# A change to a kernel

A Trainium2 kernel in Tile for eight cores. Each change is traced through the code before it is run; then its result is given, and at the end why.

## The inputs

From the reference program:

~~~python
kernel_name = 'mk_xattn_ffn_d1_seqx_r4_ad2f57'
~~~

The reference program's inputs, by name, type and shape, before any split over the cores:

~~~text
x: bfloat16 [4, 512, 512]
ctx_2048: bfloat16 [4, 512, 512]
L0_xattn_Wq: bfloat16 [512, 512]
L0_xattn_bq: bfloat16 [512]
L0_xattn_Wkv: bfloat16 [512, 1024]
L0_xattn_bkv: bfloat16 [1024]
L0_xattn_Wp: bfloat16 [512, 512]
L0_xattn_bp: bfloat16 [512]
L0_ffn_router_w: bfloat16 [32, 512]
L0_ffn_expert_bias: bfloat16 [32]
L0_ffn_gate_w: bfloat16 [32, 256, 512]
L0_ffn_up_w: bfloat16 [32, 256, 512]
L0_ffn_down_w: bfloat16 [32, 512, 256]
L0_ffn_shared_gate_w: bfloat16 [256, 512]
L0_ffn_shared_up_w: bfloat16 [256, 512]
L0_ffn_shared_down_w: bfloat16 [512, 256]
~~~

## The kernel

This version passes the check below.

~~~python
import numpy as np
import concourse.bass as bass
from concourse import mybir
from concourse.kernels.custom_comms.mesh import (
    tile_mesh_allgather_device,
    tile_mesh_alltoall_device,
    tile_mesh_reducescatter_device,
)
BF = mybir.dt.bfloat16
F16 = mybir.dt.float16
F32 = mybir.dt.float32
I8 = mybir.dt.int8
I32 = mybir.dt.int32
U32 = mybir.dt.uint32
AF = mybir.ActivationFunctionType
ALU = mybir.AluOpType
AX = mybir.AxisListType
ET = mybir.EngineType
GROUPS = [list(range(8))]
CAPS = [3, 3, 2, 2]
STARTS = [0, 3, 6, 8]
NT = 10
LN255 = float(np.log(255.0))
def input_shard_spec():
    tok = (("core_a", "core_b"), "hbm", None)
    ex = (("core_a", "core_b", "hbm"), None, None)
    return {
        "x": tok,
        "ctx_2048": tok,
        "L0_ffn_gate_w": ex,
        "L0_ffn_up_w": ex,
        "L0_ffn_down_w": ex,
    }
def kernel(tc, ins, outs):
    nc = tc.nc
    V, S, G, T, Y = nc.vector, nc.scalar, nc.gpsimd, nc.tensor, nc.sync
    out = outs[0]
    hds = [nc.dram_tensor(f"hn_all{t}", [1025, 512], F16) for t in range(2)]
    pds = [nc.dram_tensor(f"moe_part{t}", [1024 + 384, 512], BF) for t in range(2)]
    pools = []
    def pool(name, space="sb", **kw):
        cm = tc.sbuf_pool(name=name, bufs=1, **kw) if space == "sb" else tc.psum_pool(name=name, bufs=1, **kw)
        return cm
    with pool("const") as cp, pool("main") as mp, pool("wts") as wp, pool("p1") as p1:
        id32 = cp.tile([128, 128], F32, name="id32")
        id16 = cp.tile([128, 128], F16, name="id16")
        idbf = cp.tile([128, 128], BF, name="idbf")
        eye = np.eye(128)
        d_id32 = nc.inline_tensor(eye.astype(np.float32), name="c_id32")
        d_id16 = nc.inline_tensor(eye.astype(np.float16), name="c_id16")
        tab = np.zeros((128, 128 * 3), np.float16)
        tab[:, :128] = np.arange(128)[None, :]
        tab[:, 128:256] = np.triu(np.ones((128, 128)), 1)
        tab[:, 256:384] = 1.0
        d_tab = nc.inline_tensor(tab, name="c_tab")
        t32 = np.zeros((128, 160), np.float32)
        for st_, ca_ in zip(STARTS, CAPS):
            for a in range(ca_):
                t32[:, st_ + a] = 1024 + 128 * a + np.arange(128)
        t32[:, 16:20] = np.array(STARTS) * 128
        t32[:, 20:24] = np.array(CAPS) * 128
        t32[:, 24:28] = np.arange(4)
        t32[:, 28:32] = 3 - np.arange(4)
        t32[:, 32] = np.arange(128)
        t32[:, 40:40 + NT] = np.arange(NT)
        t32[:, 64:96] = np.tile(np.arange(8), 4)
        for d in range(32):
            t32[d, 96 + d] = 1.0
            t32[32 + d, 96 + d] = 1.0
        t32[64, 128] = 1.0
        t32[96, 128] = 1.0
        d_t32 = nc.inline_tensor(t32, name="c_t32")
        tabs = cp.tile([128, 384], F16, name="tabs")
        t32s = cp.tile([128, 160], F32, name="t32s")
        S.preload_act_table_set("natural_log_exp_and_others")
        xs = mp.tile([128, 2, 512], BF, name="xs")
        cs = mp.tile([128, 2, 512], BF, name="cs")
        wq = mp.tile([128, 4, 512], BF, name="wq")
        wkv = mp.tile([128, 4, 1024], BF, name="wkv")
        wpj = mp.tile([128, 4, 512], BF, name="wpj")
        brow = mp.tile([1, 2048], BF, name="brow")
        Y.dma_start(out=cs[:], in_=ins["ctx_2048"][0].rearrange("(t p) d -> p t d", p=128))
        S.dma_start(out=id16[:], in_=d_id16[:, :])
        wkvv = ins["L0_xattn_Wkv"][:, :].rearrange("(c p) n -> p c n", p=128)
        Y.dma_start(out=wkv[:, :, 0:512], in_=wkvv[:, :, 0:512])
        S.dma_start(out=xs[:], in_=ins["x"][0].rearrange("(t p) d -> p t d", p=128))
        Y.dma_start(out=wq[:], in_=ins["L0_xattn_Wq"][:, :].rearrange("(c p) n -> p c n", p=128))
        S.dma_start(out=brow[0:1, 512:1536], in_=ins["L0_xattn_bkv"][:].unsqueeze(0))
        Y.dma_start(out=brow[0:1, 0:512], in_=ins["L0_xattn_bq"][:].unsqueeze(0))
        Y.dma_start(out=wkv[:, :, 512:1024], in_=wkvv[:, :, 512:1024])
        Y.dma_start(out=id32[:], in_=d_id32[:, :])
        Y.dma_start(out=t32s[:], in_=d_t32[:, :])
        Y.dma_start(out=tabs[:], in_=d_tab[:, :])
        V.tensor_copy(idbf[:], id16[:])
        iota = tabs[:, 0:128]
        upper = tabs[:, 128:256]
        ones16 = tabs[:, 256:384]
        fold = t32s[:, 96:129]
        onesbf = cp.tile([1, 128], BF, name="onesbf")
        V.memset(onesbf[:], 1.0)
        ones32 = cp.tile([128, 128], F32, name="ones32")
        V.memset(ones32[:], 1.0)
        eps = cp.tile([128, 1], F32, name="eps")
        V.memset(eps[:], 1e-5)
        krow = mp.tile([128, 2, 16, 64], F16, name="krow")
        qrow = mp.tile([128, 2, 2, 8, 64], F16, name="qrow")
        KA = [mp.tile([128, 2048], F16, name=f"KA{h}") for h in range(2)]
        QS = mp.tile([128, 2, 2, 1024], F16, name="QS")
        v16 = mp.tile([128, 16, 64], F16, name="v16")
        corr = [mp.tile([128, 1], F32, name=f"corr{h}") for h in range(2)]
        ot = [mp.tile([128, 8, 64], F16, name=f"ot{t}") for t in range(2)]
        orx = [mp.tile([128, 8, 64], F16, name=f"orx{t}") for t in range(2)]
        G.memset(krow[:].rearrange("p h k d -> p (h k d)").bitcast(F32), 0.0)
        G.memset(krow[:, :, :, 32:34].rearrange("p h k d -> p (h k) d"), 1.0)
        G.memset(qrow[:].rearrange("p h t r d -> p (h t r d)").bitcast(F32), 0.0)
        for h in range(2):
            V.memset(corr[h][:], 0.0)
        wgu = wp.tile([128, 5, 4, 512], BF, name="wgu")
        wd = wp.tile([128, 5, 2, 512], BF, name="wd")
        rwT = wp.tile([128, 4, 32], F32, name="rwT")
        ebias = wp.tile([128, 32], F32, name="ebias")
        zero = wp.tile([128, 2048], BF, name="zero")
        with pool("p1ps", "ps") as pp:
            def quantize(ps, fac, dst):
                amax = p1.tile([128, 16], F32, name="amax", bufs=2)
                inv = p1.tile([128, 16], F32, name="inv", bufs=2)
                qi = p1.tile([128, 16, 32], I8, name="qi", bufs=2)
                pv = ps[:].rearrange("p (h d) -> p h d", d=32)
                V.tensor_reduce(out=amax[:], in_=pv, op=ALU.max, axis=AX.X, apply_absolute_value=True)
                V.tensor_scalar(out=amax[:], in0=amax[:], scalar1=fac / 127.0, scalar2=1e-8, op0=ALU.mult, op1=ALU.max)
                V.reciprocal(inv[:], amax[:])
                if fac != 1.0:
                    V.tensor_scalar(out=inv[:], in0=inv[:], scalar1=fac, scalar2=None, op0=ALU.mult)
                V.tensor_tensor(out=qi[:], in0=pv, in1=inv[:].unsqueeze(2).broadcast_to([128, 16, 32]), op=ALU.mult)
                G.tensor_tensor(out=dst.rearrange("p s (h d) -> p s h d", d=32), in0=qi[:].rearrange("p (s h) d -> p s h d", h=2),
                                in1=amax[:].rearrange("p (s h) -> p s h", h=2).unsqueeze(3).broadcast_to([128, 8, 2, 32]), op=ALU.mult)
            def project(srcT, t, w, w0, b0):
                ps = pp.tile([128, 512], F32, name="proj", bufs=3)
                for c in range(4):
                    T.matmul(ps[:], srcT[:, c, t * 128:(t + 1) * 128], w[:, c, w0:w0 + 512], start=(c == 0), stop=False)
                T.matmul(ps[:], onesbf[0:1, :], brow[0:1, b0:b0 + 512], start=False, stop=True)
                return ps
            warm = p1.tile([128, 512], F16, name="warm")
            V.memset(warm[:], 0.0)
            wps = pp.tile([128, 512], F32, name="vps", bufs=1)
            for _ in range(14):
                T.matmul(wps[:], warm[:, 0:128], warm[:], start=True, stop=True)
            cT = p1.tile([128, 4, 256], BF, name="cT")
            ct_ps = pp.tile([128, 4, 2, 128], BF, name="trb", bufs=2)
            for t in range(2):
                for c in range(4):
                    T.transpose(ct_ps[:, c, t, :], cs[:, t, c * 128:(c + 1) * 128], idbf[:])
            V.tensor_copy(cT[:], ct_ps[:].rearrange("p c t q -> p c (t q)"))
            mv = p1.tile([128, 2, 2], F32, name="mv")
            for t in range(2):
                st = p1.tile([128, 6], F32, name="st", bufs=2)
                V.bn_stats(st[:], xs[:, t, :])
                V.bn_aggr(mv[:, t, :], st[:])
            lnv = p1.tile([128, 2], F32, name="lnv")
            rstd = p1.tile([128, 2], F32, name="rstd")
            S.activation(lnv[:], mv[:, :, 1], AF.Ln, bias=eps[:, 0:1])
            S.activation(rstd[:], lnv[:], AF.Exp, scale=-0.5)
            xh = p1.tile([128, 2, 512], F16, name="xh")
            for t in range(2):
                V.tensor_scalar(out=xh[:, t, :], in0=xs[:, t, :], scalar1=mv[:, t, 0:1], scalar2=rstd[:, t:t + 1],
                                op0=ALU.subtract, op1=ALU.mult)
            xT = p1.tile([128, 4, 256], F16, name="xT")
            xt_ps = pp.tile([128, 4, 2, 128], F16, name="trb", bufs=2)
            for t in range(2):
                for c in range(4):
                    T.transpose(xt_ps[:, c, t, :], xh[:, t, c * 128:(c + 1) * 128], id16[:])
            S.copy(xT[:], xt_ps[:].rearrange("p c t q -> p c (t q)"))
            send = {n: p1.tile([128, 8, 2, 64], F16, name=f"{n}send") for n in "kqv"}
            recv = {n: p1.tile([128, 8, 2, 64], F16, name=f"{n}recv") for n in "kqv"}
            def exchange(n):
                tile_mesh_alltoall_device(tc, recv[n][:].rearrange("p r t d -> p r (t d)"),
                                          send[n][:].rearrange("p r t d -> p r (t d)"), replica_groups=GROUPS)
            for t in range(2):
                quantize(project(cT, t, wkv, 0, 512), 1.0, send["k"][:, :, t, :])
            exchange("k")
            for t in range(2):
                quantize(project(xT, t, wq, 0, 0), float(1.0 / np.sqrt(np.float32(32.0))), send["q"][:, :, t, :])
            exchange("q")
            for t in range(2):
                ps = project(cT, t, wkv, 512, 1024)
                S.copy(send["v"][:, :, t, :], ps[:].rearrange("p (s d) -> p s d", d=64))
            exchange("v")
            def transposed(dst, rows, eng):
                ps = pp.tile([128, 8, 128], F16, name="trb", bufs=2)
                for i in range(8):
                    for u in range(2):
                        T.transpose(ps[64 * u:64 * u + 64, i, :], rows[:, i, :], id16[:], tile_position=(0, 64 * u))
                (S.copy if eng else V.tensor_copy)(dst, ps[:].rearrange("p a b -> p (a b)"))
            for h in range(2):
                src = recv["k"][:, :, :, h * 32:(h + 1) * 32].rearrange("p r t d -> p (r t) d")
                if h:
                    G.tensor_copy(krow[:, h, :, 0:32], src)
                else:
                    S.copy(krow[:, h, :, 0:32], src)
                for half in range(2):
                    transposed(KA[h][:, half * 1024:(half + 1) * 1024], krow[:, h, half * 8:half * 8 + 8], half)
            for t in range(2):
                for h in range(2):
                    src = recv["q"][:, :, t, h * 32:(h + 1) * 32]
                    if h == 0:
                        V.tensor_copy(qrow[:, h, t, :, 0:32], src)
                    else:
                        G.tensor_copy(qrow[:, h, t, :, 0:32], src)
                    transposed(QS[:, h, t, :], qrow[:, h, t], 1)
        def value_units(ptile):
            vr = recv["v"]
            vv = vr[:].rearrange("p r t d -> p (r t) d")
            va = p1.tile([128, 64], F32, name="va")
            V.tensor_reduce(out=va[:], in_=vr[:].rearrange("p r t d -> p d (r t)"), op=ALU.max, axis=AX.X, apply_absolute_value=True)
            yield 2
            vt_ps = ptile([128, 512], F32)
            T.transpose(vt_ps[0:64, 0:128], va[:], id32[:])
            vs = p1.tile([64, 2], F32, name="vs")
            V.tensor_reduce(out=vs[:, 0:1], in_=vt_ps[0:64, 0:128], op=ALU.max, axis=AX.X)
            V.tensor_scalar(out=vs[:, 0:1], in0=vs[:, 0:1], scalar1=1.0 / 127.0, scalar2=1e-8, op0=ALU.mult, op1=ALU.max)
            V.reciprocal(vs[:, 1:2], vs[:, 0:1])
            dg = p1.tile([64, 2, 64], F32, name="dg")
            for i in range(2):
                G.tensor_scalar(out=dg[:, i, :], in0=id32[0:64, 0:64], scalar1=vs[:, i:i + 1], scalar2=1.0, op0=ALU.mult, op1=ALU.mult)
            yield 4
            vb_ps = ptile([128, 512], F32)
            T.matmul(vb_ps[:, 0:128], ones32[0:64, :], dg[:].rearrange("p a b -> p (a b)"), start=True, stop=True)
            vbc = p1.tile([128, 2, 64], F32, name="vbc")
            S.copy(vbc[:].rearrange("p a b -> p (a b)"), vb_ps[:, 0:128])
            vi = p1.tile([128, 16, 64], I8, name="vi")
            G.tensor_tensor(out=vi[:], in0=vv, in1=vbc[:, 1:2, :].broadcast_to([128, 16, 64]), op=ALU.mult)
            G.tensor_tensor(out=v16[:], in0=vi[:], in1=vbc[:, 0:1, :].broadcast_to([128, 16, 64]), op=ALU.mult)
            yield 6
            c_ps = ptile([128, 512], F32)
            for h in range(2):
                for k in range(16):
                    T.matmul(c_ps[0:32, h:h + 1], v16[:, k, h * 32:(h + 1) * 32], ones16[:, 0:1], start=(k == 0), stop=(k == 15))
                S.mul(corr[h][0:32, :], c_ps[0:32, h:h + 1], -1024.0)
        def weight_units(ptile):
            raws = {}
            def load(n):
                e, m = units[n]
                raw = p1.tile([128, 1024], BF, name="raw", bufs=5)
                if m < 2:
                    if e < 4:
                        src = ins["L0_ffn_gate_w" if m == 0 else "L0_ffn_up_w"][e]
                    else:
                        src = ins["L0_ffn_shared_gate_w" if m == 0 else "L0_ffn_shared_up_w"][:, :]
                    rv = raw[:].rearrange("p (k d) -> p k d", k=2)
                    Y.dma_start(out=rv, in_=src.rearrange("(k p) d -> p k d", p=128))
                else:
                    src = ins["L0_ffn_down_w"][e] if e < 4 else ins["L0_ffn_shared_down_w"][:, :]
                    rv = raw[:].rearrange("p (c i) -> p c i", c=4)
                    Y.dma_start(out=rv, in_=src.rearrange("(c p) i -> p c i", p=128))
                raws[n] = rv
            units = [(e, m) for e in (4, 0, 1, 2, 3) for m in range(3)]
            for n in range(5):
                load(n)
            rw = p1.tile([32, 512], BF, name="rw")
            Y.dma_start(out=rw[:], in_=ins["L0_ffn_router_w"][:, :])
            ebb = p1.tile([128, 32], BF, name="ebb")
            Y.dma_start(out=ebb[:], in_=ins["L0_ffn_expert_bias"][:].partition_broadcast(128))
            Y.dma_start(out=wpj[:], in_=ins["L0_xattn_Wp"][:, :].rearrange("(c p) n -> p c n", p=128))
            Y.dma_start(out=brow[0:1, 1536:2048], in_=ins["L0_xattn_bp"][:].unsqueeze(0))
            for n, (e, m) in enumerate(units):
                rv = raws.pop(n)
                if m < 2:
                    ps = ptile([128, 4, 2, 128], BF)
                    for c in range(4):
                        for k in range(2):
                            T.transpose(ps[:, c, k, :], rv[:, k, c * 128:(c + 1) * 128], idbf[:])
                    S.copy(wgu[:, e, :, m * 256:(m + 1) * 256], ps[:].rearrange("p c k i -> p c (k i)"))
                else:
                    ps = ptile([128, 2, 4, 128], BF)
                    for k in range(2):
                        for c in range(4):
                            T.transpose(ps[:, k, c, :], rv[:, c, k * 128:(k + 1) * 128], idbf[:])
                    S.copy(wd[:, e, :, :], ps[:].rearrange("p k c i -> p k (c i)"))
                if n + 5 < 15:
                    load(n + 5)
                yield 1
            ps = ptile([128, 4, 2, 128], BF)
            for c in range(4):
                T.transpose(ps[:, c, 0, 0:32], rw[:, c * 128:(c + 1) * 128], idbf[0:32, 0:32])
            S.copy(rwT[:], ps[:, :, 0, 0:32])
            G.tensor_copy(ebias[:], ebb[:])
        x1 = mp.tile([128, 2, 512], F32, name="x1")
        hT16 = mp.tile([128, 2, 4, 128], F16, name="hT16")
        wl = [mp.tile([128, 8, 4], F32, name=f"wl{t}") for t in range(2)]
        idxg = [mp.tile([128, NT], U32, name=f"idxg{t}") for t in range(2)]
        idxs = [mp.tile([128, NT], U32, name=f"idxs{t}") for t in range(2)]
        wsl = [mp.tile([128, NT], F32, name=f"wsl{t}") for t in range(2)]
        eri = [mp.tile([1, 4], I32, name=f"eri{t}") for t in range(2)]
        def zero_fill(t):
            Y.dma_start(out=hds[t][1024:1025, :], in_=zero[0:1, 0:512].bitcast(F16))
            pdv = pds[t][:, :].rearrange("(a p) d -> p a d", p=128)
            for i, n in ((0, 4), (4, 4), (8, 3)):
                Y.dma_start(out=pdv[:, i:i + n, :], in_=zero[:, 0:512 * n].rearrange("p (a d) -> p a d", d=512))
        def token_stage(t, p3, ptile):
            ops = ptile([128, 4, 128], F16)
            for c in range(4):
                T.transpose(ops[:, c, :], orx[t][:, 2 * c:2 * c + 2, :], id16[:])
            oT = p3.tile([128, 4, 128], F16, name="oT")
            S.copy(oT[:], ops[:])
            yield 2
            ps = ptile([128, 512], F32)
            for c in range(4):
                T.matmul(ps[:], oT[:, c, :], wpj[:, c, :], start=(c == 0), stop=False)
            T.matmul(ps[:], onesbf[0:1, :], brow[0:1, 1536:2048], start=False, stop=True)
            V.tensor_tensor(out=x1[:, t, :], in0=ps[:], in1=xs[:, t, :], op=ALU.add)
            st = p3.tile([128, 6], F32, name="st")
            mv = p3.tile([128, 2], F32, name="mv")
            V.bn_stats(st[:], x1[:, t, :])
            V.bn_aggr(mv[:], st[:])
            rs = p3.tile([128, 1], F32, name="rs")
            S.activation(rs[:], mv[:, 1:2], AF.Ln, bias=eps[:, 0:1])
            S.activation(rs[:], rs[:], AF.Exp, scale=-0.5)
            hn = p3.tile([128, 512], F32, name="hn")
            V.tensor_scalar(out=hn[:], in0=x1[:, t, :], scalar1=mv[:, 0:1], scalar2=rs[:, 0:1], op0=ALU.subtract, op1=ALU.mult)
            hn16 = p3.tile([128, 512], F16, name="hn16")
            yield 6
            hps = ptile([128, 4, 128], F32)
            for c in range(4):
                T.transpose(hps[:, c, :], hn[:, c * 128:(c + 1) * 128], id32[:])
            hT32 = p3.tile([128, 4, 128], F32, name="hT32")
            V.tensor_copy(hT32[:], hps[:])
            G.tensor_copy(hn16[:], hn[:])
            G.tensor_copy(hT16[:, t, :, :], hT32[:])
            yield 3
            lps = ptile([128, 512], F32)
            for c in range(4):
                T.matmul(lps[:, 0:32], hT32[:, c, :], rwT[:, c, :], start=(c == 0), stop=(c == 3))
            lg = p3.tile([128, 32], F32, name="lg")
            na_ = p3.tile([128, 32], F32, name="na_")
            sc = p3.tile([128, 32], F32, name="sc")
            sb = p3.tile([128, 32], F32, name="sb")
            V.tensor_copy(lg[:], lps[:, 0:32])
            V.scalar_tensor_tensor(out=na_[:], in0=lg[:], scalar=-1.0, in1=lg[:], op0=ALU.mult, op1=ALU.min)
            S.activation(na_[:], na_[:], AF.Exp)
            S.activation(na_[:], na_[:], AF.Ln, bias=1.0)
            V.scalar_tensor_tensor(out=sc[:], in0=lg[:], scalar=0.0, in1=na_[:], op0=ALU.max, op1=ALU.add)
            V.tensor_scalar(out=sc[:], in0=sc[:], scalar1=1e-19, scalar2=None, op0=ALU.max)
            S.activation(sc[:], sc[:], AF.Ln)
            S.activation(sc[:], sc[:], AF.Exp, scale=0.5)
            V.tensor_tensor(out=sb[:], in0=sc[:], in1=ebias[:], op=ALU.add)
            m8 = p3.tile([128, 8], F32, name="m8")
            V.max(m8[:], sb[:])
            V.scalar_tensor_tensor(out=sc[:], in0=sb[:], scalar=m8[:, 3:4], in1=sc[:], op0=ALU.is_ge, op1=ALU.mult)
            sm = p3.tile([128, 1], F32, name="sm")
            V.tensor_reduce(out=sm[:], in_=sc[:], op=ALU.add, axis=AX.X)
            V.tensor_scalar(out=sm[:], in0=sm[:], scalar1=1e-20, scalar2=None, op0=ALU.add)
            V.reciprocal(sm[:], sm[:])
            wsend = p3.tile([128, 8, 4], F32, name="wsend")
            V.tensor_scalar(out=wsend[:].rearrange("p a b -> p (a b)"), in0=sc[:], scalar1=sm[:, 0:1], scalar2=None, op0=ALU.mult)
            tile_mesh_alltoall_device(tc, wl[t][:], wsend[:], replica_groups=GROUPS)
            tile_mesh_allgather_device(tc, hds[t][0:1024, :].rearrange("(r p) d -> r p d", p=128), hn16[:],
                                       "R p d -> S R p d", replica_groups=GROUPS)
        def slot_lists(t, p4, ptile):
            msk = p4.tile([128, 4, 8], F32, name="msk")
            wle = p4.tile([128, 4, 8], F32, name="wle")
            V.tensor_copy(wle[:], wl[t][:].rearrange("p j e -> p e j"))
            V.tensor_scalar(out=msk[:], in0=wle[:], scalar1=0.0, scalar2=None, op0=ALU.is_gt)
            rc16 = p4.tile([128, 4], F16, name="rc16")
            with nc.allow_low_precision(reason="counts up to 8 are exact"):
                V.tensor_reduce(out=rc16[:], in_=msk[:], op=ALU.add, axis=AX.X)
            yield 3
            cps = ptile([128, 512], F32)
            T.matmul(cps[:, 0:4], upper, rc16[:], start=True, stop=True)
            T.matmul(cps[:, 4:8], ones16, rc16[:], start=True, stop=True)
            bt = p4.tile([128, 8], F32, name="bt")
            V.tensor_copy(bt[:], cps[:, 0:8])
            pos = p4.tile([128, 4, 8], F32, name="pos")
            for e in range(4):
                V.tensor_tensor_scan(out=pos[:, e, :], data0=ones32[:, 0:8], data1=msk[:, e, :], initial=bt[:, e:e + 1], op0=ALU.mult, op1=ALU.add)
            tt = p4.tile([128, 4], F32, name="tt")
            V.scalar_tensor_tensor(out=tt[:], in0=bt[:, 4:8], scalar=4.0, in1=t32s[:, 28:32], op0=ALU.mult, op1=ALU.add)
            gt = p4.tile([128, 4, 4], F32, name="gt")
            V.tensor_tensor(out=gt[:], in0=tt[:].unsqueeze(1).broadcast_to([128, 4, 4]), in1=tt[:].unsqueeze(2).broadcast_to([128, 4, 4]), op=ALU.is_gt)
            rk = p4.tile([128, 4], F32, name="rk")
            V.tensor_reduce(out=rk[:], in_=gt[:], op=ALU.add, axis=AX.X)
            eq = p4.tile([128, 4, 4], F32, name="eq")
            V.tensor_tensor(out=eq[:], in0=rk[:].unsqueeze(2).broadcast_to([128, 4, 4]), in1=t32s[:, 24:28].unsqueeze(1).broadcast_to([128, 4, 4]), op=ALU.is_equal)
            sel = p4.tile([128, 3, 4, 4], F32, name="sel")
            V.tensor_tensor(out=sel[:, 0], in0=eq[:], in1=t32s[:, 16:20].unsqueeze(1).broadcast_to([128, 4, 4]), op=ALU.mult)
            V.tensor_tensor(out=sel[:, 1], in0=eq[:], in1=t32s[:, 20:24].unsqueeze(1).broadcast_to([128, 4, 4]), op=ALU.mult)
            V.tensor_tensor(out=sel[:, 2], in0=eq[:].rearrange("p e r -> p r e"), in1=t32s[:, 24:28].unsqueeze(1).broadcast_to([128, 4, 4]), op=ALU.mult)
            sc3 = p4.tile([128, 3, 4], F32, name="sc3")
            V.tensor_reduce(out=sc3[:], in_=sel[:], op=ALU.add, axis=AX.X)
            V.tensor_copy(eri[t][:], sc3[0:1, 2, :])
            ok = p4.tile([128, 4, 8], F32, name="ok")
            V.tensor_tensor(out=ok[:], in0=pos[:], in1=sc3[:, 1, :].unsqueeze(2).broadcast_to([128, 4, 8]), op=ALU.is_le)
            V.tensor_tensor(out=ok[:], in0=ok[:], in1=msk[:], op=ALU.mult)
            V.tensor_tensor(out=pos[:], in0=pos[:], in1=sc3[:, 0, :].unsqueeze(2).broadcast_to([128, 4, 8]), op=ALU.add)
            V.tensor_tensor(out=pos[:], in0=pos[:], in1=ok[:], op=ALU.mult)
            V.tensor_scalar(out=pos[:], in0=pos[:], scalar1=-1.0, scalar2=None, op0=ALU.add)
            ai = p4.tile([128, 32], I32, name="ai")
            af = p4.tile([128, 32], F32, name="af")
            bfr = p4.tile([128, 32], F32, name="bfr")
            posf = pos[:].rearrange("p e j -> p (e j)")
            V.tensor_scalar(out=ai[:], in0=posf, scalar1=1.0 / 128.0, scalar2=0.5 / 128.0 - 0.5, op0=ALU.mult, op1=ALU.add)
            V.tensor_copy(af[:], ai[:])
            V.scalar_tensor_tensor(out=bfr[:], in0=af[:], scalar=-128.0, in1=posf, op0=ALU.mult, op1=ALU.add)
            vals = p4.tile([128, 4, 32, NT], F16, name="vals")
            V.tensor_tensor(out=vals[:, 0], in0=af[:].unsqueeze(2).broadcast_to([128, 32, NT]),
                            in1=t32s[:, 40:40 + NT].unsqueeze(1).broadcast_to([128, 32, NT]), op=ALU.is_equal)
            V.tensor_scalar(out=vals[:, 1], in0=vals[:, 0], scalar1=t32s[:, 32:33], scalar2=None, op0=ALU.mult)
            V.tensor_tensor(out=vals[:, 2], in0=vals[:, 0], in1=t32s[:, 64:96].unsqueeze(2).broadcast_to([128, 32, NT]), op=ALU.mult)
            V.tensor_tensor(out=vals[:, 3], in0=vals[:, 0], in1=wle[:].rearrange("p e j -> p (e j)").unsqueeze(2).broadcast_to([128, 32, NT]), op=ALU.mult)
            yield 16
            lps = ptile([128, 4, NT], F32)
            for i in range(32):
                oh = p4.tile([128, 128], F16, name="oh", bufs=8)
                V.tensor_scalar(out=oh[:], in0=iota, scalar1=bfr[:, i:i + 1], scalar2=None, op0=ALU.is_equal)
                T.matmul(lps[:], oh[:], vals[:, :, i, :], start=(i == 0), stop=(i == 31))
            lst = p4.tile([128, 4, NT], F32, name="lst")
            V.tensor_copy(lst[:], lps[:])
            idf = p4.tile([128, NT], F32, name="idf")
            du = p4.tile([128, NT], F32, name="du")
            V.scalar_tensor_tensor(out=idf[:], in0=lst[:, 2], scalar=128.0, in1=lst[:, 1], op0=ALU.mult, op1=ALU.add)
            V.tensor_scalar(out=du[:], in0=lst[:, 0], scalar1=-1.0, scalar2=-1.0, op0=ALU.add, op1=ALU.mult)
            V.tensor_tensor(out=du[:], in0=du[:], in1=t32s[:, 0:NT], op=ALU.mult)
            V.tensor_tensor(out=idf[:], in0=du[:], in1=idf[:], op=ALU.add)
            V.tensor_copy(idxs[t][:], idf[:])
            V.tensor_scalar(out=idxg[t][:], in0=idf[:], scalar1=1024.0, scalar2=None, op0=ALU.min)
            V.tensor_copy(wsl[t][:], lst[:, 3])
        with pool("at") as ap, pool("atps", "ps", reuse_waits="tile") as pp:
            order = [(h, t, g) for t in range(2) for h in range(2) for g in range(2)]
            def small(shape, dt):
                return pp.tile(shape, dt, name="ST", bufs=3)
            def q_augmented(i):
                h, t, g = order[i]
                ps = small([128, 4, 128], F16)
                for qt in range(4):
                    for u in range(2):
                        T.transpose(ps[64 * u:64 * u + 64, qt, :], qrow[:, h, t, 4 * g + qt], id16[:], tile_position=(0, 64 * u))
                dst = ap.tile([128, 512], F16, name="qa", bufs=2)
                V.tensor_copy(dst[:], ps[:].rearrange("p a b -> p (a b)"))
                return dst
            qa_t, pm_t, er = {}, {}, {}
            def score_piece(p):
                i, q = divmod(p, 8)
                h, t, g = order[i]
                qt, pc = divmod(q, 2)
                if q == 0:
                    pm_t[i] = ap.tile([128, 4, 2], F32, name="pm", bufs=2)
                k0 = 2 * pc
                ps = pp.tile([128, 2, 512], F32, name="S", bufs=2)
                for j in range(2):
                    row = 64 * j
                    T.matmul(ps[:, j, :], QS[row:row + 64, h, t, g * 512 + qt * 128:g * 512 + (qt + 1) * 128],
                             KA[h][row:row + 64, (k0 + j) * 512:(k0 + j + 1) * 512], start=True, stop=True, tile_position=(row, 0))
                V.tensor_reduce(out=pm_t[i][:, qt, pc:pc + 1], in_=ps[:].rearrange("p a b -> p (a b)"), op=ALU.max, axis=AX.X)
                if q == 7:
                    nm = ap.tile([128, 4], F32, name="nm", bufs=2)
                    V.tensor_reduce(out=nm[:], in_=pm_t[i][:], op=ALU.max, axis=AX.X, negate=True)
                    hi = qrow[:, h, t, 4 * g:4 * g + 4, 32]
                    lo = qrow[:, h, t, 4 * g:4 * g + 4, 33]
                    V.tensor_scalar(out=hi, in0=nm[:], scalar1=LN255, scalar2=None, op0=ALU.add)
                    V.scalar_tensor_tensor(out=lo, in0=nm[:], scalar=LN255, in1=hi, op0=ALU.add, op1=ALU.subtract)
            acc_t = {}
            def exp_step(i, kp):
                h, t, g = order[i]
                sts = [pp.tile([128, 512], F32, name="ST", bufs=3) for _ in range(2)]
                for j in (1, 0):
                    kt = 2 * kp + j
                    T.matmul(sts[j][:], KA[h][64 * j:64 * j + 64, kt * 128:(kt + 1) * 128], qa_t[i][64 * j:64 * j + 64, :],
                             start=True, stop=True, tile_position=(64 * j, 0))
                e = ap.tile([128, 2, 512], F16, name="e", bufs=7)
                r = ap.tile([128, 2, 512], F16, name="r", bufs=7)
                for j in range(2):
                    S.activation(e[:, j, :], sts[j][:], AF.Exp)
                G.tensor_scalar(out=r[:].rearrange("p a b -> p (a b)"), in0=e[:].rearrange("p a b -> p (a b)"),
                                scalar1=1024.0, scalar2=1.0, op0=ALU.add, op1=ALU.mult)
                er[(i, kp)] = (e, r)
            def av_step(i, kp):
                h, t, g = order[i]
                if kp == 0:
                    acc_t[i] = pp.tile([128, 512], F32, name="acc", bufs=1)
                acc = acc_t[i]
                e, r = er.pop((i, kp))
                for j in range(2):
                    T.matmul(acc[32 * j:32 * j + 32, :], v16[:, 2 * kp + j, h * 32:(h + 1) * 32], r[:, j, :], start=(kp == 0), stop=(kp == 7),
                             tile_position=(0, 32 * j))
                    T.matmul(acc[64 + 32 * j:96 + 32 * j, :], ones16[:, 0:32], e[:, j, :], start=(kp == 0), stop=(kp == 7),
                             tile_position=(0, 64 + 32 * j))
                if kp == 7:
                    av = ap.tile([128, 512], F32, name="av", bufs=2)
                    S.activation(av[:], acc[:], AF.Identity, bias=corr[h][:, 0:1])
                    av_t[i] = av
            av_t = {}
            def finish(i):
                    h, t, g = order[i]
                    av = av_t.pop(i)
                    fo_ = small([128, 4, 64], F32)
                    for qt in range(4):
                        T.matmul(fo_[:, qt, 0:33], av[:, qt * 128:(qt + 1) * 128], fold, start=True, stop=True)
                    rz = ap.tile([128, 4], F32, name="rz", bufs=2)
                    V.reciprocal(rz[:], fo_[:, :, 32])
                    V.tensor_tensor(out=ot[t][:, 4 * g:4 * g + 4, h * 32:(h + 1) * 32], in0=fo_[:, :, 0:32],
                                    in1=rz[:].unsqueeze(2).broadcast_to([128, 4, 32]), op=ALU.mult)
                    if i in (3, 7):
                        tile_mesh_alltoall_device(tc, orx[i // 4][:], ot[i // 4][:], replica_groups=GROUPS)
            LEAD = 6
            tasks = []
            def add(at, *gens):
                tasks.append([at, [x for x in gens]])
            def run(step):
                for tk in tasks:
                    while tk[1] and tk[0] <= step:
                        try:
                            tk[0] += next(tk[1][0]) or 0
                        except StopIteration:
                            tk[1].pop(0)
            def zeroing():
                tc.keep_in_program_order(G.memset(zero[:].bitcast(F32), 0.0))
                zero_fill(0)
                zero_fill(1)
                yield 0
            add(-8 - LEAD, value_units(small))
            add(-8 - LEAD, weight_units(small))
            add(8, zeroing())
            add(42, token_stage(0, ap, small))
            with tc.manual_schedule(engines={ET.PE}):
                for g_ in range(-8 - LEAD, 64 + 7):
                    p = g_ + 8 + LEAD
                    if p < 64:
                        score_piece(p)
                    if p % 8 == 4 and 8 < p < 72:
                        qa_t[(p - 8) // 8] = q_augmented((p - 8) // 8)
                    if 0 <= g_ < 64:
                        exp_step(g_ // 8, g_ % 8)
                    if g_ >= 5 and g_ % 2 == 1 and g_ - 4 < 64:
                        for k in (g_ - 5, g_ - 4):
                            av_step(k // 8, k % 8)
                    if g_ % 8 == 6 and g_ > 8:
                        finish(g_ // 8 - 1)
                    run(g_)
                run(1000)
        with pool("p5", reuse_waits="tile") as p5, pool("p5ps", "ps", reuse_waits="tile") as pp:
            def misc(shape, dt):
                return pp.tile(shape, dt, name="misc", bufs=2)
            def ffn(xT, wi, y_out):
                gu = pp.tile([128, 512], F32, name="gu", bufs=2)
                for c in range(4):
                    rhs = wgu[:, wi, c, :] if isinstance(wi, int) else wgu[:, bass.ds(wi, 1), c, :]
                    T.matmul(gu[:], xT[:, c, :], rhs, start=(c == 0), stop=(c == 3))
                cl = p5.tile([128, 512], BF, name="cl", bufs=3)
                V.tensor_scalar(out=cl[:], in0=gu[:], scalar1=7.0, scalar2=-7.0, op0=ALU.min, op1=ALU.max)
                ex = p5.tile([128, 256], F32, name="ex", bufs=3)
                S.activation(ex[:], cl[:, 0:256], AF.Exp, scale=-1.0)
                gu_ = p5.tile([128, 256], F32, name="gu_", bufs=3)
                G.tensor_tensor(out=gu_[:], in0=cl[:, 0:256], in1=cl[:, 256:512], op=ALU.mult)
                V.tensor_scalar(out=ex[:], in0=ex[:], scalar1=1.0, scalar2=None, op0=ALU.add)
                V.reciprocal(ex[:], ex[:])
                hh = p5.tile([128, 256], BF, name="hh", bufs=3)
                V.tensor_tensor(out=hh[:], in0=ex[:], in1=gu_[:], op=ALU.mult)
                hp = pp.tile([128, 2, 128], BF, name="hp", bufs=1)
                for k in range(2):
                    T.transpose(hp[:, k, :], hh[:, k * 128:(k + 1) * 128], idbf[:])
                hT = p5.tile([128, 2, 128], BF, name="hT", bufs=3)
                V.tensor_copy(hT[:], hp[:])
                yp = pp.tile([128, 512], F32, name="yp", bufs=2)
                for k in range(2):
                    rhs = wd[:, wi, k, :] if isinstance(wi, int) else wd[:, bass.ds(wi, 1), k, :]
                    T.matmul(yp[:], hT[:, k, :], rhs, start=(k == 0), stop=(k == 1))
                y_out(yp)
            def gathers(t):
                res = []
                for a in range(NT):
                    xg = p5.tile([128, 512], F16, name=f"xg{a}", bufs=2)
                    G.indirect_dma_start(out=xg[:], out_offset=None, in_=hds[t][:, :],
                                         in_offset=bass.IndirectOffsetOnAxis(ap=idxg[t][:, a:a + 1], axis=0))
                    res.append(xg)
                return res
            def experts(t, xgs):
                ers = [nc.values_load(eri[t][0:1, r:r + 1], engines=(ET.PE,), min_val=0, max_val=3) for r in range(4)]
                for r in range(4):
                    grp = f"phase{t}_{r}"
                    for a in range(STARTS[r], STARTS[r] + CAPS[r]):
                        xp = pp.tile([128, 4, 128], F16, name="xp", bufs=1)
                        for c in range(4):
                            T.transpose(xp[:, c, :], xgs[a][:, c * 128:(c + 1) * 128], id16[:])
                        xT = p5.tile([128, 4, 128], F16, name="xTt", bufs=3)
                        S.copy(xT[:], xp[:])
                        def slot_out(yp, a=a, grp=grp):
                            ys = p5.tile([128, 512], BF, name="ys", bufs=6)
                            S.activation(ys[:], yp[:], AF.Copy, scale=wsl[t][:, a:a + 1])
                            i = G.indirect_dma_start(out=pds[t][:, :], out_offset=bass.IndirectOffsetOnAxis(ap=idxs[t][:, a:a + 1], axis=0),
                                                     in_=ys[:], in_offset=None, compute_op=ALU.add)
                            tc.declare_no_dep(i.ins, group=grp, reason="disjoint rows")
                            tc.add_to_no_dep_group(grp, i.ins)
                        ffn(xT, ers[r], slot_out)
            def shared(t):
                def shared_out(yp):
                    V.tensor_tensor(out=x1[:, t, :], in0=yp[:], in1=x1[:, t, :], op=ALU.add)
                ffn(hT16[:, t, :, :], 4, shared_out)
            fin = p5.tile([128, 2, 512], BF, name="fin")
            ov = out[:, :, :].rearrange("b n d -> (b n) d").rearrange("(r t p) d -> t p r d", t=2, p=128)
            def combine(t):
                mo = p5.tile([128, 8, 512], BF, name=f"mo{t}")
                tile_mesh_alltoall_device(tc, mo[:], pds[t][0:1024, :], "R (S p) d -> S p R d",
                                          replica_groups=GROUPS)
                ps = pp.tile([128, 512], F32, name="yp", bufs=2)
                for r in range(8):
                    T.matmul(ps[:], idbf[:], mo[:, r, :], start=(r == 0), stop=(r == 7))
                V.tensor_tensor(out=fin[:, t, :], in0=ps[:], in1=x1[:, t, :], op=ALU.add)
                fo = p5.tile([128, 8, 512], BF, name=f"mo{t}")
                tile_mesh_allgather_device(tc, fo[:], fin[:, t, :], "R P F -> S P R F", replica_groups=GROUPS)
                for q in range(2):
                    (Y if q else S).dma_start(out=ov[t][:, 4 * q:4 * q + 4], in_=fo[:, 4 * q:4 * q + 4])
            def flat(gen):
                for _ in gen:
                    pass
            flat(slot_lists(0, p5, misc))
            flat(token_stage(1, p5, misc))
            xg0 = gathers(0)
            shared(0)
            experts(0, xg0)
            flat(slot_lists(1, p5, misc))
            xg1 = gathers(1)
            combine(0)
            shared(1)
            experts(1, xg1)
            combine(1)
~~~

## The check

Each version is built for the chip and then run in the instruction-level simulator with its race detector on. The run must end, and the outputs must be finite and agree with the reference within bounds. A version can fail by a data race, a semaphore race, a deadlock, NaN or inf, wrong values, a read of memory that it has not written, or a refusal by the build. The simulator fills memory that was never written with NaN and refuses most reads of bytes that still belong to an earlier tile. Tile gives a tile its slot at its first write; tiles of one tag take their slots in the order in which the code first writes them, while other ready work may be reordered; a deadlock over slots is found when the kernel is built.

## Change 1, to the kernel above

~~~diff
--- before.py
+++ after.py
@@ -434,7 +434,7 @@
                     for u in range(2):
                         T.transpose(ps[64 * u:64 * u + 64, qt, :], qrow[:, h, t, 4 * g + qt], id16[:], tile_position=(0, 64 * u))
                 dst = ap.tile([128, 512], F16, name="qa", bufs=2)
-                V.tensor_copy(dst[:], ps[:].rearrange("p a b -> p (a b)"))
+                S.copy(dst[:], ps[:].rearrange("p a b -> p (a b)"))
                 return dst
             qa_t, pm_t, er = {}, {}, {}
             def score_piece(p):
@@ -516,12 +516,10 @@
                 zero_fill(0)
                 zero_fill(1)
                 yield 0
-            add(-8 - LEAD, value_units(small))
             add(-8 - LEAD, weight_units(small))
             add(8, zeroing())
-            add(42, token_stage(0, ap, small))
             with tc.manual_schedule(engines={ET.PE}):
-                for g_ in range(-8 - LEAD, 64 + 7):
+                for g_ in range(-8 - LEAD, 64 + 9):
                     p = g_ + 8 + LEAD
                     if p < 64:
                         score_piece(p)
@@ -532,10 +530,14 @@
                     if g_ >= 5 and g_ % 2 == 1 and g_ - 4 < 64:
                         for k in (g_ - 5, g_ - 4):
                             av_step(k // 8, k % 8)
-                    if g_ % 8 == 6 and g_ > 8:
-                        finish(g_ // 8 - 1)
+                    if g_ % 8 == 0 and g_ > 8:
+                        finish(g_ // 8 - 2)
                     run(g_)
                 run(1000)
+            with tc.high_priority():
+                for gen in (value_units(small), token_stage(0, ap, small), slot_lists(0, ap, small)):
+                    for _ in gen:
+                        pass
         with pool("p5", reuse_waits="tile") as p5, pool("p5ps", "ps", reuse_waits="tile") as pp:
             def misc(shape, dt):
                 return pp.tile(shape, dt, name="misc", bufs=2)
@@ -544,20 +546,21 @@
                 for c in range(4):
                     rhs = wgu[:, wi, c, :] if isinstance(wi, int) else wgu[:, bass.ds(wi, 1), c, :]
                     T.matmul(gu[:], xT[:, c, :], rhs, start=(c == 0), stop=(c == 3))
-                cl = p5.tile([128, 512], BF, name="cl", bufs=3)
+                cl = p5.tile([128, 512], F16, name="cl", bufs=3)
                 V.tensor_scalar(out=cl[:], in0=gu[:], scalar1=7.0, scalar2=-7.0, op0=ALU.min, op1=ALU.max)
                 ex = p5.tile([128, 256], F32, name="ex", bufs=3)
                 S.activation(ex[:], cl[:, 0:256], AF.Exp, scale=-1.0)
-                gu_ = p5.tile([128, 256], F32, name="gu_", bufs=3)
-                G.tensor_tensor(out=gu_[:], in0=cl[:, 0:256], in1=cl[:, 256:512], op=ALU.mult)
-                V.tensor_scalar(out=ex[:], in0=ex[:], scalar1=1.0, scalar2=None, op0=ALU.add)
-                V.reciprocal(ex[:], ex[:])
-                hh = p5.tile([128, 256], BF, name="hh", bufs=3)
-                V.tensor_tensor(out=hh[:], in0=ex[:], in1=gu_[:], op=ALU.mult)
-                hp = pp.tile([128, 2, 128], BF, name="hp", bufs=1)
+                S.activation(ex[:], ex[:], AF.Ln, bias=1.0)
+                sg = p5.tile([128, 256], F16, name="sg", bufs=3)
+                S.activation(sg[:], ex[:], AF.Exp, scale=-1.0)
+                gu_ = p5.tile([128, 256], F16, name="gu_", bufs=3)
+                V.tensor_tensor(out=gu_[:], in0=cl[:, 0:256], in1=cl[:, 256:512], op=ALU.mult)
+                hh = p5.tile([128, 256], F16, name="hh", bufs=3)
+                V.tensor_tensor(out=hh[:], in0=sg[:], in1=gu_[:], op=ALU.mult)
+                hp = pp.tile([128, 2, 128], F16, name="hp", bufs=1)
                 for k in range(2):
-                    T.transpose(hp[:, k, :], hh[:, k * 128:(k + 1) * 128], idbf[:])
-                hT = p5.tile([128, 2, 128], BF, name="hT", bufs=3)
+                    T.transpose(hp[:, k, :], hh[:, k * 128:(k + 1) * 128], id16[:])
+                hT = p5.tile([128, 2, 128], F16, name="hT", bufs=3)
                 V.tensor_copy(hT[:], hp[:])
                 yp = pp.tile([128, 512], F32, name="yp", bufs=2)
                 for k in range(2):
@@ -584,7 +587,7 @@
                         S.copy(xT[:], xp[:])
                         def slot_out(yp, a=a, grp=grp):
                             ys = p5.tile([128, 512], BF, name="ys", bufs=6)
-                            S.activation(ys[:], yp[:], AF.Copy, scale=wsl[t][:, a:a + 1])
+                            V.tensor_scalar(out=ys[:], in0=yp[:], scalar1=wsl[t][:, a:a + 1], scalar2=None, op0=ALU.mult)
                             i = G.indirect_dma_start(out=pds[t][:, :], out_offset=bass.IndirectOffsetOnAxis(ap=idxs[t][:, a:a + 1], axis=0),
                                                      in_=ys[:], in_offset=None, compute_op=ALU.add)
                             tc.declare_no_dep(i.ins, group=grp, reason="disjoint rows")
@@ -611,7 +614,6 @@
             def flat(gen):
                 for _ in gen:
                     pass
-            flat(slot_lists(0, p5, misc))
             flat(token_stage(1, p5, misc))
             xg0 = gathers(0)
             shared(0)
~~~

### Trace

1. The hunks, in order.
   - `q_augmented`: the evacuation of the `ST` PSUM tile into `qa` moves from `V.tensor_copy` to `S.copy`.
   - Task list: `value_units(small)` and `token_stage(0, ap, small)` leave `tasks`. The `g_` range ends at 73 instead of 71.
   - `finish`: from `g_ % 8 == 6`, index `g_ // 8 - 1`, to `g_ % 8 == 0`, index `g_ // 8 - 2`.
   - After the manual block: a `tc.high_priority()` block runs `value_units`, `token_stage(0)` and `slot_lists(0)` to their end, with `ap` and tag `ST`.
   - `ffn`: `cl`, `gu_`, `hh`, `hp`, `hT` become F16; the sigmoid becomes Exp, Ln, Exp on ScalarE with a new `sg`; the product moves from GpSimd to VectorE.
   - `slot_out`: scaling by `wsl` moves from ScalarE to VectorE.
   - `flat(slot_lists(0, p5, misc))` is removed from the last section.

2. `S.copy(dst[:], ps[:].rearrange("p a b -> p (a b)"))`. Input: F16 in PSUM, 512 elements. Output: F16 in SBUF. The Trainium skill's PSUM page lets ScalarE read any dtype at a multiple of its size. Both tiles keep the same tags and buffer counts. Closed.

3. Does the new `finish` index visit each group once, after its `av` exists? Trips: `g_ = 16` gives 0, `g_ = 40` gives 3, `g_ = 72` gives 7, and `range(-14, 73)` includes 72. `av_t[i]` is set by `av_step(i, 7)`, that is k = 8i+7, reached at `g_ - 4 = 8i + 7`, so `g_ = 8i + 11`: 11, 35 and 67 for i = 0, 3, 7. `finish(i)` comes at 8i+16: 16, 40, 72. Tag `av` has two buffers; `av` of i+1 is written at 8i+19 and that of i+2 at 8i+27, both after `finish(i)` in the code. No KeyError and no overrun. Closed by `av_t[i] = av`.

4. Moving `value_units`: who writes `v16` and `corr`?
   - `v16 = mp.tile([128, 16, 64], F16, name="v16")` has no memset, unlike `krow` and `qrow`.
   - Its only write is in `value_units`: `G.tensor_tensor(out=v16[:], in0=vi[:], in1=vbc[:, 0:1, :]...)`.
   - `corr` has `V.memset(corr[h][:], 0.0)` and is then filled by `S.mul(corr[h][0:32, :], c_ps[0:32, h:h + 1], -1024.0)`, again only in `value_units`.
   - The readers outside `value_units` are `T.matmul(acc[32 * j:32 * j + 32, :], v16[:, 2 * kp + j, h * 32:(h + 1) * 32], r[:, j, :], ...)` and `S.activation(av[:], acc[:], AF.Identity, bias=corr[h][:, 0:1])`.

5. Code order in the passing kernel: `add(-8 - LEAD, value_units(small))` starts at `g_ = -14`. The generator advances at -14, then +2 to -12, +4 to -8, +6 to -2. At -8 it runs the third section, which writes `v16`, and at -2 the last one, which writes `corr`. The first `av_step` comes at `g_ = 5`, so the write precedes the read.

6. Code order after the change: nothing in `tasks` is `value_units` any more. `tasks` holds `weight_units` and `zeroing`. At `g_ = 5`, `for k in (g_ - 5, g_ - 4)` gives k = 0 and 1, so `av_step(0, 0)` emits a matmul with stationary operand `v16[:, 0, 0:32]`. A middle trip, `g_ = 35`, reads tiles for k = 30 and 31, and the last, `g_ = 67`, those for k = 62 and 63. All 64 steps are emitted, and the loop and `run(1000)` end, before `for gen in (value_units(small), ...)` creates the first instruction that writes `v16`.

7. Could `tc.high_priority()` bring the write ahead of the reads? Dependencies are tracked per instruction, as they are traced, by the tile's access history. A read traced with no earlier write has no RAW edge. The later write of `v16` gets a WAR edge on the reads already in the history. A priority chooses among ready instructions; the write is not ready until those reads are done. So the priority cannot put the write first. The PE instructions in the loop are also kept in written order by `manual_schedule(engines={ET.PE})`.

8. Could `v16` hold useful bytes by chance? No DMA, memset or copy names it earlier. `recv["v"]` arrives through `exchange("v")`, but only `vr`/`vv` in `value_units` read that. So the matmul at `g_ = 5` takes an operand that has never been written. The tile also has no slot yet, since the slot comes with the first write, which waits on the reads: the same fault could be met by the builder as a refusal or as a cycle. If the simulator is reached, the bytes are NaN-filled or belong to an earlier tile.

9. `corr` is read as 0.0 from its memset, so the `-1024` correction would be missing from every `av`. Alone that would be finite and wrong; it comes after step 8.

10. `token_stage(0)` after the loop: `orx[0]` is written by the all-to-all in `finish(3)` at `g_ = 40`; `rwT` and `ebias` by `weight_units`, drained by `run(1000)` at the latest; `wpj` by its DMA there. `slot_lists(0)` reads `wl[0]`, which `token_stage(0)` sends for. These orders hold.

11. Room for `slot_lists` in `ap`: `vals` 2560 bytes, `oh` 8 × 256 = 2048, the rest under 4 KiB. A rough total is const 3, main 63, wts 35, p1 35 and ap 50, about 186 KiB against about 208 KiB. Closed. `small([128, 4, NT], F32)` is 160 bytes, inside an `ST` bank.

12. `ffn`: `cl` is clamped to ±7, so F16 holds it, and products reach at most 49. Exp(-x) is at most about 1097; Ln with bias 1.0 then Exp with scale -1 gives 1/(1+e^-x), finite. `ex` is updated in place on one engine through Tile's tracking. The `hp` transpose has F16 input, output and `id16`, in one dtype. `T.matmul(yp[:], hT[:, k, :], rhs...)` pairs F16 with BF, two 16-bit operands, as do `oT` with `wpj`. `gu_` on VectorE reads SBUF only. No fault found.

13. `slot_out`: VectorE reads `yp` from PSUM as its one tensor input, with `wsl[t][:, a:a + 1]` as a pointer scalar in SBUF, and writes BF to SBUF. Only one tensor comes from PSUM. Closed.

14. Removed `slot_lists(0, p5, misc)`: `idxg[0]`, `idxs[0]`, `wsl[0]` and `eri[0]` are now written in the new block, ahead of `gathers(0)` and `experts(0, xg0)`. Closed.

15. Weighing. The read of `v16` by `av_step(0, 0)` with no earlier write holds on every schedule, because the only writer is traced later and ordered behind the reads. The stale `corr` ranks second. Other hunks close. The forecast is a read of never-written memory; a build-time refusal or a slot cycle are the other forms the same fault may take.

Verdict before the run: it reads memory that it has not written, or goes out of bounds (chance of passing: 3 in 100).

### Result

The version read memory that it had not written, or went out of bounds.

~~~text
concourse.bass_interp.WorkerFailure: Worker process crashed during simulation: 1 (exit code 1), 2 (exit code 1), 3 (exit code 1), 4 (exit code 1), 5 (exit code 1), 6 (exit code 1), 7 (exit code 1), 8 (exit code 1)
Worker 1 raised RuntimeError: Attempt to read data for sbuf tensor v16_141 (id: 25) accessed memory that's uninitialized
(The other workers' errors are in this exception's `raised`, and on stderr.)
~~~

## Trying a fix

Step 6 found this fault: the message's v16_141 is the tile v16, read by av_step(0, 0) although value_units, its only writer, is traced after the loop. Returning value_units to tasks at -8 - LEAD restores both writes, v16 and the corr of step 9, before their readers.

~~~diff
--- before.py
+++ after.py
@@ -517,4 +517,5 @@
                 zero_fill(1)
                 yield 0
+            add(-8 - LEAD, value_units(small))
             add(-8 - LEAD, weight_units(small))
             add(8, zeroing())
@@ -536,5 +537,5 @@
                 run(1000)
             with tc.high_priority():
-                for gen in (value_units(small), token_stage(0, ap, small), slot_lists(0, ap, small)):
+                for gen in (token_stage(0, ap, small), slot_lists(0, ap, small)):
                     for _ in gen:
                         pass
~~~

The third section of value_units again runs at g_ = -8 and the last at -2, before the first av_step at g_ = 5. No tile or buffer is added, so the space total is unchanged. What remains is the part the first fault hid: token_stage(0) and slot_lists(0) after the loop at high priority, their exchanges now behind that of finish(7), and the F16 path in ffn. Steps 10 to 14 find these sound, so a pass is likely. Chance of passing: 85 in 100.

The patched version was refused by the build.

~~~text
(TensorTensor: I-233)Source Kernel "test_kernel:timed_kernel"File "kernel.py",line 135 [INTERNAL_ERROR] [NCC_IBIR766] Instruction I-233 (TensorTensor) cannot run on engine Pool: the Pool engine does not support a mixed int/float TensorTensor (in0=int8, in1=float32). This is an instruction-specific engine requirement. Please check if the opcode is allowed to run on this engine with this exact instruction configuration. - Please open a support ticket at https:/issues/new. You may also be able to obtain more information using the 'XLA_IR_DEBUG' and 'XLA_HLO_DEBUG' environment variables.
~~~

### A second try, on top of the first

The run-time read of v16 is not reported again; the build now refuses another instruction, so this run does not show how the first patch computes. Line 135, counted from the printed kernel, is the G.tensor_tensor in quantize: in0 is the I8 tile qi and in1 the F32 tile amax, the int8 and float32 of the message. Change 1 did not touch that line, and the kernel above prints it as well. The multiply that writes v16 has the same pair, vi in I8 and vbc in F32. A repair has to take such mixed products off Pool. VectorE converts integer operands to fp32 and already writes qi from floats, so it needs no further tile. The product that writes vi has float inputs but an I8 output; it moves too, as a precaution.

~~~diff
--- before.py
+++ after.py
@@ -133,5 +133,5 @@
                     V.tensor_scalar(out=inv[:], in0=inv[:], scalar1=fac, scalar2=None, op0=ALU.mult)
                 V.tensor_tensor(out=qi[:], in0=pv, in1=inv[:].unsqueeze(2).broadcast_to([128, 16, 32]), op=ALU.mult)
-                G.tensor_tensor(out=dst.rearrange("p s (h d) -> p s h d", d=32), in0=qi[:].rearrange("p (s h) d -> p s h d", h=2),
+                V.tensor_tensor(out=dst.rearrange("p s (h d) -> p s h d", d=32), in0=qi[:].rearrange("p (s h) d -> p s h d", h=2),
                                 in1=amax[:].rearrange("p (s h) -> p s h", h=2).unsqueeze(3).broadcast_to([128, 8, 2, 32]), op=ALU.mult)
             def project(srcT, t, w, w0, b0):
@@ -229,6 +229,6 @@
             S.copy(vbc[:].rearrange("p a b -> p (a b)"), vb_ps[:, 0:128])
             vi = p1.tile([128, 16, 64], I8, name="vi")
-            G.tensor_tensor(out=vi[:], in0=vv, in1=vbc[:, 1:2, :].broadcast_to([128, 16, 64]), op=ALU.mult)
-            G.tensor_tensor(out=v16[:], in0=vi[:], in1=vbc[:, 0:1, :].broadcast_to([128, 16, 64]), op=ALU.mult)
+            V.tensor_tensor(out=vi[:], in0=vv, in1=vbc[:, 1:2, :].broadcast_to([128, 16, 64]), op=ALU.mult)
+            V.tensor_tensor(out=v16[:], in0=vi[:], in1=vbc[:, 0:1, :].broadcast_to([128, 16, 64]), op=ALU.mult)
             yield 6
             c_ps = ptile([128, 512], F32)
~~~

No Pool tensor_tensor with an integer operand is left; the other G compute calls in the printed code work on floats. All operands of the three moved products lie in SBUF and start at partition 0, and int8 values are exact in fp32. Tile orders the new engine's accesses, and no space is added. The risks are a further refusal behind this one and a value difference in the F16 ffn path, neither of which has been seen in a run. Chance of passing: 80 in 100.

The patched version passed the check.

The pass confirms that `v16` now has its write before its reads and that the build accepts the moved products; the patched version was not run on a chip. The first fault is cured. The second try says that a repair "has to" take the mixed products off Pool. That is too strict: the message refuses only the mixed pair of inputs, so giving both inputs a float type first would answer it as well (not run). Given up are the late, high-priority place of `value_units` and Pool's share of three products. The move of the product into `vi` was a precaution that no run tested alone, and the F16 path in `ffn` is likewise not proven by itself.

## Why change 1 failed

The first rule below decides change 1; the second decides only the refusal of the first try. A read waits only for writes traced before it, a rule that comes from Tile's tracking of each tile's accesses. Before the change, the first entry in `tasks` kept the third section of `value_units` at `g_ = -8`, ahead of every `av_step`. On a chip the attention product of the failing version would take whatever bytes lay in SBUF (not run).

The second rule comes from the build's own message: the build can refuse a Pool tensor-tensor instruction with one integer and one float input. Change 1 did not bring those lines in; the kernel above prints them too, and no run shows why they were accepted there.

The trace in hindsight. Step 6 decided it, with steps 4 and 7 ruling out another writer and the priority. Step 8's "the same fault could be met by the builder as a refusal or as a cycle" was a guess: the failing version reached the simulator, which named `v16` as an SBUF tensor. That also settles step 15's doubt about a slot cycle, and "NaN-filled or belong to an earlier tile" resolves to uninitialized. In step 11 "main 63" recounts to about 61 KiB, "p1 35" to about 34 and "ap 50" to about 47, so the total is nearer 180 KiB than 186, with no effect on the conclusion.

These numbers hold on a recount: -14, -12, -8, -2; 8i+11; 8i+16; 2560 and 2048 bytes. Step 9's missing `corr` term is real, masked by the earlier stop; in the patched version `corr` is written at `g_ = -2` and first read at 11. Step 4 quotes the product that writes `v16` on Pool, but the trace does not test its int8 and float32 inputs, the same pair of types over which the first try was refused at line 135.

To carry over. When a generator moves out of an interleaved schedule to a later place, list the tiles that it writes, also those that a memset elsewhere only starts off, as with `corr`, and check that each of its writes comes, in traced order, before the reads that need it; a priority block does not move a write ahead of reads already traced. Check also the input dtypes of each Pool tensor-tensor instruction, in lines that the change leaves alone as well.
